# A change to a kernel

A Trainium2 kernel in raw Bass. Each change is traced through the code before it is run; then its result is given, and at the end why.

## The inputs

From the reference program:

~~~python
kernel_name = 'mk_macaron_d2_jaxref_r4_4fc705'
~~~

The reference program's inputs, by name, type and shape:

~~~text
L0_attn_x: float32 [4, 1024, 256]
L0_attn_Wqkv: float32 [768, 256]
L0_attn_bqkv: float32 [768]
L0_attn_Wpre: float32 [16, 16]
L0_attn_Wpost: float32 [16, 16]
L0_attn_Wout: float32 [256, 256]
L0_attn_bout: float32 [256]
L0_ffn_Wr: float32 [256, 8]
L0_ffn_br: float32 [8]
L0_ffn_W_up: float32 [4, 256, 682]
L0_ffn_b_up: float32 [4, 682]
L0_ffn_W_down: float32 [8, 682, 256]
L0_ffn_b_down: float32 [8, 256]
L1_attn_w_qkv: float32 [256, 768]
L1_attn_proj_matrix: float32 [16, 16, 64]
L1_attn_w_out: float32 [256, 256]
L1_attn_b_out: float32 [256]
L1_ffn_W_r: float32 [256, 256]
L1_ffn_W_k: float32 [256, 256]
L1_ffn_W_v: float32 [256, 256]
L1_ffn_mu_r: float32 [256]
L1_ffn_mu_k: float32 [256]
~~~

## The kernel

This version passes the check below. Parts that the changes do not touch are left out, as marked.

~~~python
import math
from contextlib import ExitStack, contextmanager
import concourse.bass as bass
from concourse import mybir
P = 128
ALU = mybir.AluOpType
ACT = mybir.ActivationFunctionType
F32 = mybir.dt.float32
BF16 = mybir.dt.bfloat16
I32 = mybir.dt.int32
AX_X = mybir.AxisListType.X
BATCH, SEQ, DIM = 4, 1024, 256
KC = DIM // P
TILES = BATCH * SEQ // P
CHUNK = 512
CT = CHUNK // P
# ... lines 17 to 30 left out
    def sem(n):
        taken.append(nc.alloc_semaphore(name=f"{name}_{n}"))
        return taken[-1]
# ... lines 34 to 37 left out
    def __init__(self, nc, g, sem, x_in=None):
# ... lines 39 to 72 left out
        sb = lambda n, s, d=F32: ctx.enter_context(nc.sbuf_tensor(n, s, d))
# ... lines 74 to 82 left out
        sem = ctx.enter_context(stage_semaphores(nc, "out"))
# ... lines 84 to 92 left out
def channel_mix(nc, g, name, w_r, w_k, w_v, mu_r, mu_k, x_in=None):
    with ExitStack() as ctx:
        sb = lambda n, s, d=F32: ctx.enter_context(nc.sbuf_tensor(f"{name}_{n}", s, d))
        ps = lambda n, s: ctx.enter_context(nc.psum_tensor(f"{name}_{n}", s, F32))
        sem = ctx.enter_context(stage_semaphores(nc, name))
# ... lines 98 to 104 left out
        gate = sb("gate", [P, CT, DIM])
# ... lines 106 to 108 left out
        psT = ps("psT", [P, KC, CHUNK])
# ... lines 110 to 144 left out
        def _(dve):
            def normalise(n):
                for t in range(CT):
                    tile = n * CT + t
                    last = nc.vector.tensor_scalar(
                        xn[:, t, :], g.x[:, bass.ds(tile, 1), :].rearrange("p a d -> p (a d)"),
                        g.aggr[:, bass.ds(tile, 1), 0], g.rstd[:, bass.ds(tile, 1)], ALU.subtract, ALU.mult)
# ... lines 152 to 159 left out
            def step(n, slot, left):
# ... lines 161 to 163 left out
                if left >= 2:
                    dve.wait_ge(transposed, n + 2)
                    normalise(n + 2)
                if left >= 1:
# ... lines 168 to 171 left out
                nc.vector.scalar_tensor_tensor(delta[:, slot], psV[:, :, :], 0.5, gate[:, :, :], ALU.mult, ALU.mult).then_inc(delta_ready, 1)
# ... lines 173 to 183 left out
        def _(pool):
            def difference(n, slot):
                pool.wait_ge(xT_ready, n + 2)
                pool.wait_ge(mixed_ready, n + 1)
                nc.gpsimd.tensor_tensor(diff[:, :, :], xT[:, slot, :, 1:CHUNK + 1], xT[:, slot, :, 0:CHUNK], ALU.subtract).then_inc(diff_ready, 1)
            def step(n, slot, left):
# ... lines 190 to 192 left out
                if left >= 1:
# ... lines 194 to 205 left out
        def _(act):
            def copy_transposed(n, slot):
                act.wait_ge(transposed, n + 1)
                act.wait_ge(mixed_ready, n + 1)
                if slot == 0:
                    nc.scalar.copy(xT[:, 1, :, 0:1], psT[:, :, CHUNK - 1:CHUNK])
                nc.scalar.copy(xT[:, slot, :, 1:CHUNK + 1], psT[:, :, :]).then_inc(xT_ready, 1)
            def step(n, slot, left):
                if left >= 1:
# ... lines 215 to 217 left out
                nc.scalar.activation(gate[:, :, :], psR[:, :, :], ACT.Sigmoid).then_inc(gate_ready, 1)
# ... lines 219 to 223 left out
        def _(pe):
            def transposes(n):
                pe.wait_ge(xn_ready, n + 1)
                pe.wait_ge(xT_ready, n + 1)
                for t in range(CT):
                    for c in range(KC):
                        last = nc.tensor.transpose(psT[:, c, t * P:(t + 1) * P], xn[:, t, c * P:(c + 1) * P], g.ident[:, :])
                last.then_inc(transposed, 1)
            def step(n, slot, left):
# ... lines 233 to 237 left out
                if left >= 1:
# ... lines 239 to 267 left out
def talking_heads(nc, g, x_dram, w_qkv, b_qkv, w_pre, w_post, w_post_all, w_out, b_out, cos, sin, same_token):
    with ExitStack() as ctx:
        sb = lambda n, s, d=F32: ctx.enter_context(nc.sbuf_tensor(f"at_{n}", s, d))
        ps = lambda n, s: ctx.enter_context(nc.psum_tensor(f"at_{n}", s, F32))
        sem = ctx.enter_context(stage_semaphores(nc, "at"))
# ... lines 273 to 320 left out
        psT = psO[:, :, :].rearrange("p c i -> p (c i)")
        const_in = sem("const_in")
# ... lines 323 to 368 left out
        def groups(eng, b, step):
            def quad(t, q, left=SLOTS, after_tile=False):
                for slot in range(SLOTS):
                    step(b, t, q * SLOTS + slot, slot, min(left + SLOTS - 1 - slot, SLOTS), after_tile)
# ... lines 373 to 383 left out
            quad(BT - 1, quads - 1, left=0)
        @block.sync
        def _(sp):
# ... lines 387 to 389 left out
            for dst, src in ((wqkv[:, :, :], w_qkv.rearrange("(c p) d -> p c d", p=P)),
# ... lines 391 to 396 left out
                sp.dma_start(dst, src).then_inc(const_in, 16)
            sp.wait_ge(wout_zero, 1)
            for q in range(4):
                own = slice(q * 32 + (q % 2) * HD, q * 32 + (q % 2) * HD + HD)
                sp.dma_start(wout[own], w_out[own]).then_inc(const_in, 16)
# ... lines 402 to 410 left out
        def _(dve):
# ... lines 412 to 415 left out
            def layer_norm(b):
# ... lines 417 to 426 left out
                for t in range(BT):
                    nc.vector.tensor_scalar(xn[:, t, :], x_next[:, t, :], aggr[:, t, 0:1], rstd[:, t:t + 1],
                                            ALU.subtract, ALU.mult).then_inc(xn_ready, 1)
# ... lines 430 to 432 left out
            dve.wait_ge(const_in, 16 * CONSTS)
# ... lines 434 to 445 left out
            nc.vector.scalar_tensor_tensor(wp_lo[:, :], flat_post, rescale[:, 0:1], wp_hi[:, :], ALU.mult, ALU.subtract).then_inc(const_ready, 1)
# ... lines 447 to 460 left out
            def low_p(n, slot):
                dve.wait_ge(p_hi_done, made(n))
                nc.vector.scalar_tensor_tensor(p_lo[:, slot, :], p_full[:, slot, :], rsum[:, slot:slot + 1],
                                               p_hi[:, slot, :], ALU.mult, ALU.subtract).then_inc(p_lo_done, 1)
            def step(b, t, k, slot, left, after_tile):
                n = b * GROUPS + t * TG + k
                ahead = (slot + 2) % SLOTS
                if left >= 2:
                    row_max(n + 2, ahead)
                if left >= 1:
                    low_p(n + 1, (slot + 1) % SLOTS)
                if left >= SLOTS:
                    high_q(b, t * TG + k + SLOTS, slot)
                if left >= 2:
                    row_sum(n + 2, ahead)
            with dve.Fori(0, BATCH) as b:
                def k_low(t):
                    m = b * BT + t
                    dve.wait_ge(qk_copied, m + 1)
                    cols = slice(t * P, (t + 1) * P)
                    nc.vector.tensor_tensor(k_lo[:, :, cols], psT[:, 256:512].rearrange("p (c i) -> p c i", c=KC),
                                            k_hi[:, :, cols].bitcast(F32), ALU.subtract).then_inc(qk_ready, 1)
                for t in range(BT):
# ... lines 484 to 498 left out
                    nc.vector.tensor_tensor(rot[:, :, 0, :], rot[:, :, 0, :], rope_a[:, :, 0, :], ALU.subtract).then_inc(rot_ready, 1)
# ... lines 500 to 522 left out
        def _(pool):
# ... lines 524 to 532 left out
            def build_q(b, k, slot):
# ... lines 534 to 539 left out
                nc.gpsimd.tensor_tensor(q_lo[:, slot], q_full[:, :, :, :].rearrange("p c g i -> p c (g i)"),
                                        q_hi[:, slot].bitcast(F32), ALU.subtract).then_inc(q_built, 1)
            def step(b, t, k, slot, left, after_tile):
                if left >= SLOTS - 1:
# ... lines 544 to 556 left out
        def _(act):
# ... lines 558 to 570 left out
            def copy_a(n, k, half):
                act.wait_ge(mixed_done, n * 2 + half + 1 + 2 * SLOTS)
                nc.scalar.copy(a[:, half * 4:half * 4 + 4, :, bass.ds(k * GI, GI)],
                               psM[:, half, :].rearrange("p (j g i) -> p j g i", j=4, g=HEADS)).then_inc(a_done, 1)
            def copy_o(b, t):
                act.wait_ge(o_done, b * BT + t + 1)
                nc.scalar.copy(oT[:, bass.ds(t, 1), :, :].rearrange("p a c i -> p (a c) i"), psO[:, :, :]).then_inc(oT_ready, 1)
            def step(b, t, k, slot, left, after_tile):
# ... lines 579 to 581 left out
                if left >= 2:
# ... lines 583 to 586 left out
            with act.Fori(0, BATCH) as b:
                def qk_copy(t):
                    m = b * BT + t
                    act.wait_ge(rot_transposed, m + 2)
                    cols = slice(t * P, (t + 1) * P)
                    nc.scalar.copy(qT[:, :, cols], psT[:, 0:256].rearrange("p (c i) -> p c i", c=KC))
                    kps = psT[:, 256:512].rearrange("p (c i) -> p c i", c=KC)
                    nc.scalar.copy(k_bf[:, :, cols], kps)
                    nc.scalar.copy(k_hi[:, :, cols], kps).then_inc(qk_copied, 1)
                def xn_copy(t):
                    m = b * BT + t
                    act.wait_ge(xn_transposed, m + 1)
                    nc.scalar.copy(xnT[:, t % 2], psM[:, t % 2, 0:DIM].rearrange("p (c i) -> p c i", c=KC)).then_inc(xnT_ready, 1)
# ... lines 600 to 612 left out
        def _(pe):
# ... lines 614 to 617 left out
            def logits(n, slot):
                pe.wait_ge(q_built, made(n))
                pe.wait_ge(exp_done, n - 1 + SLOTS)
                for half in range(2):
                    keys = slice(half * 512, half * 512 + 512)
                    k = 0
                    for c in range(KC):
                        for left, right in ((q_hi, k_hi), (q_hi, k_lo), (q_lo, k_bf)):
                            last = nc.tensor.matmul(psL[:, slot % 2, keys], left[:, slot, c, :], right[:, c, keys], start=k == 0, stop=k == 5)
                            k += 1
                last.then_inc(logits_done, 1)
            def mix(n, slot):
                pe.wait_ge(p_lo_done, made(n))
                for half in range(2):
                    pe.wait_ge(a_done, free2(n * 2 + half))
                    for j in range(4):
                        keys = slice(half * 512 + j * P, half * 512 + (j + 1) * P)
# ... lines 635 to 651 left out
            def step(b, t, k, slot, left, after_tile):
                n = b * GROUPS + t * TG + k
                if left >= 2:
# ... lines 655 to 658 left out
            with pe.Fori(0, BATCH) as b:
                def qk_transpose(t):
# ... lines 661 to 667 left out
                    for c in range(2 * KC):
                        last = nc.tensor.transpose(psT[:, c * P:(c + 1) * P], flat[:, c * P:(c + 1) * P], g.ident[:, :])
# ... lines 670 to 714 left out
def linear_attention(nc, g, name, w_qkv, proj, w_out, b_out):
    with ExitStack() as ctx:
        sb = lambda n, s, d=F32: ctx.enter_context(nc.sbuf_tensor(f"{name}_{n}", s, d))
        ps = lambda n, s: ctx.enter_context(nc.psum_tensor(f"{name}_{n}", s, F32))
        sem = ctx.enter_context(stage_semaphores(nc, name))
# ... lines 720 to 741 left out
        psT = ps("psT", [P, KC, CHUNK])
        psQ = ps("psQ", [P, 2, CHUNK])
        psF = ps("psF", [P, FS, CHUNK])
        const_in = sem("const_in")
# ... lines 746 to 781 left out
        def _(sp):
            sp.dma_start(wqkv[:, :, :], w_qkv.rearrange("(c p) d -> p c d", p=P)).then_inc(const_in, 16)
            sp.dma_start(wout[:, :, :], w_out.rearrange("(c p) d -> p c d", p=P)).then_inc(const_in, 16)
            sp.dma_start(bout[:, :], b_out.partition_broadcast(P)).then_inc(const_in, 16)
# ... lines 786 to 795 left out
        def _(dve):
            def layer_norm(b):
                for k in range(BT):
                    t = b * BT + k
                    last = nc.vector.tensor_scalar(
                        xn[:, k, :], g.x[:, bass.ds(t, 1), :].rearrange("p a d -> p (a d)"),
                        g.aggr[:, bass.ds(t, 1), 0], g.rstd[:, bass.ds(t, 1)], ALU.subtract, ALU.mult)
# ... lines 803 to 844 left out
            dve.wait_ge(const_in, 16 * 3)
# ... lines 846 to 869 left out
        def _(act):
# ... lines 871 to 875 left out
            def copy_kvT(b, half):
                act.wait_ge(kvT_done, b * 2 + (half + 1))
                nc.scalar.copy(kvT[0:QUAD * V1, 2 * half:2 * half + 2, :], psQ[0:QUAD * V1, half, :].rearrange("p (g f) -> p g f", g=2)).then_inc(kvT_ready, 1)
                act.wait_ge(kvT_ready, b * 2 + (half + 1))
                act.sem_inc(slot_free[half], 1)
            def copy_qkv(b, h):
                act.wait_ge(transposed, b * HB + (h + 1))
                nc.scalar.copy(xT[:, :, :], psT[:, :, :]).then_inc(xT_ready, 1)
                act.wait_ge(xT_ready, b * HB + (h + 1))
                act.sem_inc(psT_free, 1)
                for k in range(6):
# ... lines 887 to 895 left out
                    nc.scalar.copy(into, source).then_inc(qkv_ready, 1)
                    act.wait_ge(qkv_ready, b * QKV_UNITS + (u + 1))
                    act.sem_inc(slot_free[u % 2], 1)
            def copy_kv(b):
                act.wait_ge(kv_transposed, b + 1)
                for m in range(2):
                    rows, cols = slice(m * FEAT, (m + 1) * FEAT), slice(m * HD, (m + 1) * HD)
                    for k in range(2):
                        lo = (2 * k + m) * V1
                        source = psT[rows, :, 0:4 * QUAD * V1].rearrange("p a (j v) -> p a j v", v=QUAD * V1)[:, :, k::2, :]
                        pick = lambda a: a[rows, :, cols].rearrange("p (a j) v -> p a j v", a=2)[:, :, k::2, :]
                        nc.scalar.copy(pick(kv), source[:, :, :, lo:lo + HD]).then_inc(kv_ready, 1)
                        nc.scalar.copy(pick(k_sum), source[:, :, :, lo + HD:lo + V1].broadcast_to([FEAT, 2, 2, HD])).then_inc(kv_ready, 1)
# ... lines 909 to 936 left out
        def _(pe):
# ... lines 938 to 948 left out
            def qkv(b, h, used):
# ... lines 950 to 952 left out
                for t in range(CT):
                    for c in range(KC):
                        last = nc.tensor.transpose(psT[:, c, t * P:(t + 1) * P], xn[:, h * CT + t, c * P:(c + 1) * P], g.ident[:, :])
# ... lines 956 to 969 left out
            def body(b, more):
# ... lines 971 to 985 left out
                for pair in range(PAIRS):
                    group, k = divmod(pair, 2)
                    lo = (pair % 4) * QUAD * V1
                    last = nc.tensor.transpose(psT[:, pair // 4, lo:lo + QUAD * V1], kvT[0:QUAD * V1, group, k * P:(k + 1) * P], g.ident[0:QUAD * V1, 0:QUAD * V1])
                last.then_inc(kv_transposed, 1)
                pe.wait_ge(kv_ready, b * 8 + 8)
                for o in range(O_UNITS):
                    h, c = divmod(o, KC)
                    pe.wait_ge(psF_free, b * F_USES + (UNITS + 2 * o + 2 if o else UNITS + FS))
                    for part, left in ((1, k_sum), (0, kv)):
                        for q in range(4):
                            last = nc.tensor.matmul(psF[q * 32:(q + 1) * 32, (UNITS + 2 * o + part) % FS, :], left[:, c * 4 + q, :],
# ... lines 998 to 1009 left out
            pe.wait_ge(const_in, 16 * 3)
# ... lines 1011 to 1014 left out
EXPERTS = 8
PER_GROUP = 2
FFN = int(DIM * 4 * (2.0 / 3.0))
FB = (FFN + P - 1) // P
FLAST = FFN - (FB - 1) * P
CAPACITY = TILES * P // EXPERTS
EC = CAPACITY // P
ROW = DIM + EXPERTS
BLOCKED = 4096.0
def route(nc, g, name, w_r, b_r, rows_dram, tri, seg, tok_p, tok_t, x_in, copies):
    with ExitStack() as ctx:
        sb = lambda n, s, d=F32: ctx.enter_context(nc.sbuf_tensor(f"{name}_{n}", s, d))
        ps = lambda n, s: ctx.enter_context(nc.psum_tensor(f"{name}_{n}", s, F32))
        sem = ctx.enter_context(stage_semaphores(nc, name))
# ... lines 1029 to 1051 left out
        before = sb("before", [P, 2, EXPERTS, TILES])
# ... lines 1053 to 1055 left out
        psT = ps("psT", [P, 2, 4, KC, P])
# ... lines 1057 to 1059 left out
        const_in = sem("const_in")
# ... lines 1061 to 1084 left out
        def _(sp):
            norm.load(sp)
            for dst, src in ((wr[:, :, :], w_r.rearrange("(c p) e -> p c e", p=P)), (br[:, :], b_r.partition_broadcast(P)),
# ... lines 1088 to 1090 left out
                sp.dma_start(dst, src).then_inc(const_in, 16)
# ... lines 1092 to 1100 left out
        def _(dve):
            norm.statistics(dve)
            dve.wait_ge(const_in, 16 * 6)
            nc.vector.tensor_copy(tri_bf[:, :], tri_sb[:, :]).then_inc(const_ready, 1)
            nc.vector.memset(ones_bf[:, :], 1.0).then_inc(const_ready, 1)
            with dve.Fori(0, TILES // 4) as i:
                for k in range(4):
                    t = i * 4 + k
                    last = nc.vector.tensor_scalar(
                        g.rows[:, bass.ds(t, 1), 0:DIM].rearrange("p a d -> p (a d)"),
                        g.x[:, bass.ds(t, 1), :].rearrange("p a d -> p (a d)"),
                        g.aggr[:, bass.ds(t, 1), 0], g.rstd[:, bass.ds(t, 1)], ALU.subtract, ALU.mult)
# ... lines 1113 to 1117 left out
            nc.vector.tensor_tensor(logit[:, :, :], logit[:, :, :], top[:, :].unsqueeze(2).broadcast_to([P, TILES, EXPERTS]), ALU.subtract).then_inc(shifted, 1)
# ... lines 1119 to 1128 left out
            def keep():
                link(nc.vector.scalar_tensor_tensor(kept[:, :], psC[:, 0:EXPERTS], float(CAPACITY), cand[:, :], ALU.is_ge, ALU.mult))
                link(nc.vector.tensor_tensor(thr[:, :], thr[:, :], kept[:, :], ALU.max))
            with nc.allow_low_precision(reason="counts of at most 32 are exact in bfloat16"):
# ... lines 1133 to 1147 left out
                link(nc.vector.scalar_tensor_tensor(thr[:, :], psC[:, 0:EXPERTS], float(CAPACITY), cand[:, :], ALU.is_ge, ALU.mult))
# ... lines 1149 to 1153 left out
            dve.wait_ge(prefix_done, 1)
            link(nc.vector.tensor_copy(flat(total[:, :, :, :]), psC[:, :]))
            dve.sem_inc(total_ready, 1)
            link(nc.vector.tensor_tensor_scan(flat(running[:, :, :, :]), segment[:, :], flat(total[:, :, :, :]), 0.0, ALU.mult, ALU.add))
            link(nc.vector.tensor_tensor(flat(before[:, :, :, :]), flat(running[:, :, :, :]), flat(total[:, :, :, :]), ALU.subtract))
            dve.wait_ge(prefix_done, 2)
            link(nc.vector.tensor_tensor(flat(before[:, :, :, :]), flat(before[:, :, :, :]), psC[:, :], ALU.add))
            link(nc.vector.tensor_tensor(before[:, 1], before[:, 1], running[:, 0, :, TILES - 1:TILES].broadcast_to([P, EXPERTS, TILES]), ALU.add))
            link(nc.vector.tensor_tensor(before[:, :, :, :], before[:, :, :, :], mask[:, :, :, :], ALU.mult))
            link(nc.vector.tensor_tensor(pos[:, :, :], before[:, 0], before[:, 1], ALU.add))
            link(nc.vector.tensor_tensor(hi[:, :, :], mask[:, 0], mask[:, 1], ALU.add))
            link(nc.vector.tensor_scalar(hi[:, :, :], hi[:, :, :], -BLOCKED, BLOCKED, ALU.mult, ALU.add))
            link(nc.vector.tensor_tensor(pos[:, :, :], pos[:, :, :], hi[:, :, :], ALU.add))
            link(nc.vector.tensor_scalar(hi[:, :, :], pos[:, :, :], float(P), None, ALU.is_ge))
            for k in range(2, EC):
                link(nc.vector.scalar_tensor_tensor(hi[:, :, :], pos[:, :, :], float(k * P), hi[:, :, :], ALU.is_ge, ALU.add))
            link(nc.vector.scalar_tensor_tensor(low[:, :, :], hi[:, :, :], -float(P), pos[:, :, :], ALU.mult, ALU.add))
            for k in range(EC):
                nc.vector.tensor_scalar(values[:, :, :, k, 0], hi[:, :, :], float(k), tokp[:, 0:1], ALU.is_equal, ALU.mult)
                nc.vector.scalar_tensor_tensor(values[:, :, :, k, 1], hi[:, :, :], float(k), tokt[:, :, :], ALU.is_equal, ALU.mult)
        @block.gpsimd
        def _(pool):
            norm.roots(pool)
        @block.scalar
        def _(act):
            def copy_tokens(n):
                act.wait_ge(transposed, n + 1)
                nc.scalar.copy(xT[:, n % 2], psT[:, n % 2]).then_inc(xT_ready, 1)
            copy_tokens(0)
            for n in range(TILES // 4):
                if n + 1 < TILES // 4:
                    copy_tokens(n + 1)
                act.wait_ge(by_expert_done, n + 1)
                if n >= 2:
                    act.wait_ge(routed, n - 1)
                nc.scalar.copy(by_expert[:, n % 2], psE[0:EXPERTS, n % 2]).then_inc(by_expert_ready, 1)
            act.wait_ge(shifted, 1)
            nc.scalar.activation(logit[:, :, :], logit[:, :, :], ACT.Exp).then_inc(exp_ready, 1)
        @block.tensor
        def _(pe):
            def transposes(n, slot):
                pe.wait_ge(xn_ready, n + 1)
                for k in range(4):
                    for c in range(KC):
                        last = nc.tensor.transpose(psT[:, slot, k, c, :], g.rows[:, n * 4 + k, c * P:(c + 1) * P], g.ident[:, :])
                last.then_inc(transposed, 1)
            def to_tokens(n):
                pe.wait_ge(by_expert_ready, n + 1)
                for k in range(4):
                    last = nc.tensor.transpose(psR[:, n * 4 + k, :], by_expert[:, n % 2, k, :], g.ident[0:EXPERTS, 0:EXPERTS])
                last.then_inc(routed, 1)
            pe.wait_ge(const_ready, 2)
            pe.wait_ge(copies_done, 1)
            transposes(0, 0)
            for n in range(TILES // 4):
                slot = n % 2
                if n + 1 < TILES // 4:
                    if n >= 1:
                        pe.wait_ge(xT_ready, n)
                    transposes(n + 1, 1 - slot)
                pe.wait_ge(xT_ready, n + 1)
                if n >= 2:
                    pe.wait_ge(by_expert_ready, n - 1)
                for c in range(KC):
                    last = nc.tensor.matmul(psE[0:EXPERTS, slot], wr[:, c, :], xT[:, slot, :, c, :], start=c == 0, stop=c == KC - 1)
                last.then_inc(by_expert_done, 1)
                if n >= 1:
                    to_tokens(n - 1)
            to_tokens(TILES // 4 - 1)
            for k in range(len(EXP_STEPS) + MANTISSA + 1):
                pe.wait_ge(counted, k + 1)
                nc.tensor.matmul(psC[:, 0:EXPERTS], ones_bf[:, :], count[:, :], start=True, stop=True).then_inc(summed, 1)
            pe.wait_ge(masks_ready, 2)
            flat = mask[:, :, :, :].rearrange("p m e t -> p (m e t)")
            nc.tensor.matmul(psC[:, :], ones_bf[:, :], flat, start=True, stop=True).then_inc(prefix_done, 1)
            pe.wait_ge(total_ready, 1)
            nc.tensor.matmul(psC[:, :], tri_bf[:, :], flat, start=True, stop=True).then_inc(prefix_done, 1)
def experts(nc, g, name, x_dram, rows_dram, w_up, b_up, w_down, b_down, iota128):
    with ExitStack() as ctx:
        sb = lambda n, s, d=F32: ctx.enter_context(nc.sbuf_tensor(f"{name}_{n}", s, d))
# ... lines 1234 to 1245 stand in the diff
        number = sb("number", [P, EXPERTS, EC, 2])
        index = sb("index", [P, EXPERTS, EC], I32)
        psI = ps("psI", [P, 2, 512])
        psT = ps("psT", [P, KC, CAPACITY])
        psU = ps("psU", [P, 2, CAPACITY])
        psD = ps("psD", [P, EC, DIM])
        const_in = sem("const_in")
        gathered = [sem(f"gathered{e}") for e in range(EXPERTS)]
        iota_in = sem("iota_in")
        onehot_ready = sem("onehot_ready")
        listed = sem("listed")
        number_ready = sem("number_ready")
        index_ready = sem("index_ready")
# ... lines 1259 to 1265 stand in the diff
        y_bias = sem("y_bias")
        y_ready = sem("y_ready")
        added = sem("added")
        block = ctx.enter_context(nc.Block())
        GROUPS_ = EXPERTS // PER_GROUP
        size = lambda f: P if f < FB - 1 else FLAST
        @block.sync
        def _(sp):
            full = (FB - 1) * P
            sp.dma_start(iota_row[:, :], iota128.partition_broadcast(P)).then_inc(iota_in, 16)
            sp.dma_start(bup[:, 0:FB - 1, :], b_up[0:full, :].rearrange("(f p) g -> p f g", p=P)).then_inc(const_in, 16)
            sp.dma_start(bup[0:FLAST, FB - 1, :], b_up[full:FFN, :]).then_inc(const_in, 16)
# ... lines 1278 to 1289 stand in the diff
        def _(pool):
            for e in range(EXPERTS):
                pool.wait_ge(index_ready, e + 1)
                for k in range(EC):
                    c = e * EC + k
                    nc.gpsimd.indirect_dma_start(
                        rows[:, c, :], None, rows_dram, bass.IndirectOffsetOnAxis(ap=index[:, e, k:k + 1], axis=0)).then_inc(gathered[e], 16)
            for e in range(EXPERTS):
                pool.wait_ge(y_ready, e + 1)
                if e:
                    pool.wait_ge(added, e * EC * 16)
                for k in range(EC):
                    c = e * EC + k
                    nc.gpsimd.indirect_dma_start(
                        x_dram, bass.IndirectOffsetOnAxis(ap=index[:, e, k:k + 1], axis=0), y[:, e % 2, k, :], None,
                        compute_op=ALU.add).then_inc(added, 16)
            pool.wait_ge(added, EXPERTS * EC * 16)
        @block.vector
        def _(dve):
            dve.wait_ge(iota_in, 16)
            def make_index(e):
                dve.wait_ge(listed, e + 1)
                nc.vector.tensor_copy(number[:, e], psI[:, e % 2, 0:EC * 2].rearrange("p (k v) -> p k v", v=2)).then_inc(number_ready, 1)
                dve.wait_ge(number_ready, e + 1)
                nc.vector.scalar_tensor_tensor(index[:, e, :], number[:, e, :, 1], float(P), number[:, e, :, 0],
                                               ALU.mult, ALU.add).then_inc(index_ready, 1)
            for e in range(EXPERTS):
                if e >= 2:
                    dve.wait_ge(listed, e - 1)
                nc.vector.tensor_tensor(onehot[:, e % 2], g.place[:, e, :].unsqueeze(2).broadcast_to([P, TILES, P]),
                                        iota_row[:, :].unsqueeze(1).broadcast_to([P, TILES, P]), ALU.is_equal).then_inc(onehot_ready, 1)
                if e == 0:
                    make_index(0)
                elif e >= 2:
# ... lines 1324 to 1330 stand in the diff
                    dve.wait_ge(added, (e - 1) * EC * 16)
                nc.vector.tensor_tensor(y[:, slot], psD[:, :, :], bdown[:, e, :].unsqueeze(1).broadcast_to([P, EC, DIM]), ALU.add).then_inc(y_bias, 1)
                dve.wait_ge(y_bias, e + 1)
                for k in range(EC):
# ... lines 1335 to 1353 stand in the diff
                pe.wait_ge(onehot_ready, e + 1)
                if e >= 2:
                    pe.wait_ge(number_ready, e - 1)
                for t in range(TILES):
                    last = nc.tensor.matmul(psI[:, e % 2, 0:EC * 2], onehot[:, e % 2, t, :],
                                            g.values[:, e, t].rearrange("p k v -> p (k v)"), start=t == 0, stop=t == TILES - 1)
                last.then_inc(listed, 1)
            def take(e):
                pe.wait_ge(gathered[e], EC * 16)
                if e:
                    pe.wait_ge(rowsT_ready, e)
                for k in range(EC):
                    for c in range(KC):
# ... lines 1367 to 1405 stand in the diff
def moe(nc, g, name, a, x_dram, x_from, rows_dram, copies=()):
    with ExitStack() as ctx:
        g.place = ctx.enter_context(nc.sbuf_tensor(f"{name}_place", [P, EXPERTS, TILES], F32))
        g.values = ctx.enter_context(nc.sbuf_tensor(f"{name}_values", [P, EXPERTS, TILES, EC, 2], BF16))
        with residual(nc, g, name), nc.sbuf_tensor(f"{name}_gather_rows", [P, TILES, ROW], F32) as g.rows:
            route(nc, g, f"{name}_r", a["Wr"], a["br"], rows_dram, a["tri"], a["seg"], a["tok_p"], a["tok_t"], x_from, copies)
        experts(nc, g, f"{name}_x", x_dram, rows_dram, a["W_up"], a["b_up"], a["W_down"], a["b_down"], a["iota"])
def program(nc, a, out):
    with ExitStack() as ctx:
        g = Common()
        g.ident = ctx.enter_context(nc.sbuf_tensor("ident", [P, P], F32))
        x_dram = nc.dram_tensor("x_scratch", [TILES * P, DIM], F32).ap()
        rows_dram = nc.dram_tensor("rows_scratch", [TILES * P, ROW], F32).ap()
        moe(nc, g, "moe1", a, x_dram, a["x"], rows_dram, ((g.ident[:, :], a["ident"]), (x_dram, a["x"])))
        talking_heads(nc, g, x_dram, a["Wqkv"], a["bqkv"], a["Wpre"], a["Wpost"], a["Wpost_all"], a["Wout"], a["bout"], a["cos"], a["sin"], a["same_token"])
        moe(nc, g, "moe2", a, x_dram, x_dram, rows_dram)
        with residual(nc, g, "last"):
            channel_mix(nc, g, "mix1", a["W_r"], a["W_k"], a["W_v"], a["mu_r"], a["mu_k"], x_dram)
            linear_attention(nc, g, "lin", a["w_qkv"], a["proj_matrix"], a["w_out"], a["b_out"])
            channel_mix(nc, g, "mix2", a["W_r"], a["W_k"], a["W_v"], a["mu_r"], a["mu_k"])
            store(nc, g, out)
def kernel(**inputs):
    import numpy as _np
    import concourse.bacc as _bacc
    from concourse import mybir as _mybir
    from concourse.bass_utils import run_bass_kernel_spmd as _run
    f32 = _np.float32
    w = {name: _np.asarray(value) for name, value in inputs.items()}
    inv = (1.0 / f32(10000.0) ** (_np.arange(0, HD, 2, dtype=f32) / f32(HD))).astype(f32)
    angle = (_np.arange(SEQ, dtype=f32)[:, None] * inv[None, :]).astype(f32).astype(_np.float64)
    arrays = {
        "x": w["L0_attn_x"].reshape(BATCH * SEQ, DIM),
        "Wqkv": w["L0_attn_Wqkv"].T,
        "bqkv": w["L0_attn_bqkv"],
        "Wpre": _np.repeat(w["L0_attn_Wpre"].T, HD, axis=0),
        "Wpost": _np.repeat(w["L0_attn_Wpost"].T, GI, axis=0),
        "Wpost_all": w["L0_attn_Wpost"].reshape(-1),
        "Wout": _np.repeat(w["L0_attn_Wout"].T.reshape(OC, HEADS // OC, 1, HD, DIM), 2, axis=2).reshape(OC, P, DIM).transpose(1, 0, 2),
        "bout": w["L0_attn_bout"],
        "cos": _np.cos(angle).astype(f32),
        "sin": _np.sin(angle).astype(f32),
        "same_token": _np.tile(_np.eye(GI, dtype=f32), (HEADS, HEADS)),
        "ident": _np.eye(P, dtype=f32),
        "Wr": w["L0_ffn_Wr"],
        "br": w["L0_ffn_br"],
        "W_up": w["L0_ffn_W_up"],
        "b_up": w["L0_ffn_b_up"].T,
        "W_down": w["L0_ffn_W_down"],
        "b_down": w["L0_ffn_b_down"].reshape(-1),
        "iota": _np.arange(P, dtype=f32),
        "tri": _np.triu(_np.ones((P, P), f32), 1),
        "seg": _np.tile((_np.arange(TILES) > 0).astype(f32), 2 * EXPERTS),
        "tok_p": _np.arange(P, dtype=f32)[:, None],
        "tok_t": _np.tile(_np.arange(TILES, dtype=f32), EXPERTS),
        "w_qkv": w["L1_attn_w_qkv"],
        "proj_matrix": w["L1_attn_proj_matrix"],
        "w_out": w["L1_attn_w_out"],
        "b_out": w["L1_attn_b_out"],
        "W_r": w["L1_ffn_W_r"].T,
        "W_k": w["L1_ffn_W_k"].T,
        "W_v": w["L1_ffn_W_v"].T,
        "mu_r": w["L1_ffn_mu_r"].reshape(KC, P).T,
        "mu_k": w["L1_ffn_mu_k"].reshape(KC, P).T,
    }
    nc = _bacc.Bacc("TRN2", target_bir_lowering=False, num_devices=1)
    feed, args = {}, {}
    for name, array in arrays.items():
        array = _np.ascontiguousarray(array)
        feed[f"in_{name}"] = array
        args[name] = nc.dram_tensor(f"in_{name}", array.shape, _mybir.dt.from_np(array.dtype), kind="ExternalInput").ap()
    out = nc.dram_tensor("out", (BATCH * SEQ, DIM), F32, kind="ExternalOutput").ap()
    program(nc, args, out)
    r = _run(nc, [feed], core_ids=[0])
    return r.results[0]["out"].reshape(BATCH, SEQ, DIM)
~~~

## The check

Each version is built for the chip and then run in the instruction-level simulator with its race detector on. The run must end, and the outputs must be finite and agree with the reference within bounds. A version can fail by a data race, a semaphore race, a deadlock, NaN or inf, wrong values, a read of memory that it has not written, or a refusal by the build. The simulator fills memory that was never written with NaN and refuses most reads of bytes that still belong to an earlier tile.

## Change 1, to the kernel above

~~~diff
--- before.py
+++ after.py
@@ -1234,12 +1234,19 @@
         ps = lambda n, s: ctx.enter_context(nc.psum_tensor(f"{name}_{n}", s, F32))
         sem = ctx.enter_context(stage_semaphores(nc, name))
         rows = sb("rows", [P, EXPERTS * EC, ROW])
-        rowsT = sb("rowsT", [P, KC, CAPACITY])
+        rowsT_hi = sb("rowsT_hi", [P, KC, CAPACITY], F32R)
+        rowsT_lo = sb("rowsT_lo", [P, KC, CAPACITY], F32R)
         wup = sb("wup", [P, KC, FFN])
         bup = sb("bup", [P, FB, EXPERTS // PER_GROUP])
+        wup_hi = sb("wup_hi", [P, KC, FFN], F32R)
+        wup_lo = sb("wup_lo", [P, KC, FFN], F32R)
         wdown = sb("wdown", [P, PER_GROUP, FB, DIM])
+        wdown_hi = sb("wdown_hi", [P, FB, DIM], F32R)
+        wdown_lo = sb("wdown_lo", [P, FB, DIM], F32R)
         bdown = sb("bdown", [P, EXPERTS, DIM])
-        hidden = sb("hidden", [P, 2, FB, CAPACITY])
+        hidden = sb("hidden", [P, 2, CAPACITY])
+        hidden_hi = sb("hidden_hi", [P, 2, FB, CAPACITY], F32R)
+        hidden_lo = sb("hidden_lo", [P, 2, FB, CAPACITY], F32R)
         y = sb("y", [P, 2, EC, DIM])
         iota_row = sb("iota_row", [P, P])
         onehot = sb("onehot", [P, 2, TILES, P], BF16)
@@ -1259,7 +1266,14 @@
         up_in = sem("up_in")
         down_in = [sem(f"down_in{m}") for m in range(PER_GROUP)]
         transposed = sem("transposed")
+        rowsT_high = sem("rowsT_high")
         rowsT_ready = sem("rowsT_ready")
+        up_high = sem("up_high")
+        up_ready = sem("up_ready")
+        down_high = sem("down_high")
+        down_ready = sem("down_ready")
+        hidden_high = sem("hidden_high")
+        hidden_split = sem("hidden_split")
         up_done = sem("up_done")
         hidden_ready = sem("hidden_ready")
         down_done = sem("down_done")
@@ -1278,12 +1292,12 @@
             sp.dma_start(bdown[:, :, :].rearrange("p e d -> p (e d)"), b_down.partition_broadcast(P)).then_inc(const_in, 16)
             for gr in range(GROUPS_):
                 if gr:
-                    sp.wait_ge(up_done, gr * PER_GROUP * FB)
+                    sp.wait_ge(up_ready, gr)
                 sp.dma_start(wup[:, :, :], w_up[gr].rearrange("(c p) f -> p c f", p=P)).then_inc(up_in, 16)
                 for m in range(PER_GROUP):
                     e = gr * PER_GROUP + m
                     if gr:
-                        sp.wait_ge(down_done, e - PER_GROUP + 1)
+                        sp.wait_ge(down_ready, e - PER_GROUP + 1)
                     sp.dma_start(wdown[:, m, 0:FB - 1, :], w_down[e, 0:full, :].rearrange("(f p) d -> p f d", p=P)).then_inc(down_in[m], 16)
                     sp.dma_start(wdown[0:FLAST, m, FB - 1, :], w_down[e, full:FFN, :]).then_inc(down_in[m], 16)
         @block.gpsimd
@@ -1324,7 +1338,30 @@
                     make_index(e - 1)
             make_index(EXPERTS - 1)
             dve.wait_ge(const_in, 48)
-            for e in range(EXPERTS):
+            def low_rows(e):
+                dve.wait_ge(rowsT_high, e + 1)
+                nc.vector.tensor_tensor(rowsT_lo[:, :, :], psT[:, :, :], rowsT_hi[:, :, :].bitcast(F32), ALU.subtract).then_inc(rowsT_ready, 1)
+            def low_up(gr):
+                dve.wait_ge(up_high, gr + 1)
+                nc.vector.tensor_tensor(wup_lo[:, :, :], wup[:, :, :], wup_hi[:, :, :].bitcast(F32), ALU.subtract).then_inc(up_ready, 1)
+            def low_down(e):
+                m = e % PER_GROUP
+                dve.wait_ge(down_high, e + 1)
+                nc.vector.tensor_tensor(wdown_lo[:, 0:FB - 1, :], wdown[:, m, 0:FB - 1, :], wdown_hi[:, 0:FB - 1, :].bitcast(F32), ALU.subtract)
+                nc.vector.tensor_tensor(wdown_lo[0:FLAST, FB - 1, :], wdown[0:FLAST, m, FB - 1, :],
+                                        wdown_hi[0:FLAST, FB - 1, :].bitcast(F32), ALU.subtract).then_inc(down_ready, 1)
+            def split_hidden(e):
+                for f in range(FB):
+                    n = e * FB + f
+                    dve.wait_ge(hidden_ready, n + 1)
+                    if e >= 2 and f == 0:
+                        dve.wait_ge(down_done, e - 1)
+                    part = slice(0, size(f))
+                    nc.vector.tensor_copy(hidden_hi[part, e % 2, f, :], hidden[part, n % 2, :]).then_inc(hidden_high, 1)
+                    dve.wait_ge(hidden_high, n + 1)
+                    nc.vector.tensor_tensor(hidden_lo[part, e % 2, f, :], hidden[part, n % 2, :],
+                                            hidden_hi[part, e % 2, f, :].bitcast(F32), ALU.subtract).then_inc(hidden_split, 1)
+            def finish(e):
                 slot = e % 2
                 dve.wait_ge(down_done, e + 1)
                 if e >= 2:
@@ -1335,19 +1372,63 @@
                     c = e * EC + k
                     last = nc.vector.tensor_scalar(y[:, slot, k, :], y[:, slot, k, :], rows[:, c, DIM + e:DIM + e + 1], 0.5, ALU.mult, ALU.mult)
                 last.then_inc(y_ready, 1)
+            low_up(0)
+            low_rows(0)
+            split_hidden(0)
+            low_down(0)
+            low_rows(1)
+            for e in range(EXPERTS):
+                if e + 1 < EXPERTS:
+                    split_hidden(e + 1)
+                if e + 2 < EXPERTS:
+                    if e % PER_GROUP == 0:
+                        low_up(e // PER_GROUP + 1)
+                    low_rows(e + 2)
+                finish(e)
+                if e + 1 < EXPERTS:
+                    low_down(e + 1)
         @block.scalar
         def _(act):
-            act.wait_ge(const_in, 48)
-            for e in range(EXPERTS):
+            def high_rows(e):
                 act.wait_ge(transposed, e + 1)
-                nc.scalar.copy(rowsT[:, :, :], psT[:, :, :]).then_inc(rowsT_ready, 1)
+                if e:
+                    act.wait_ge(up_done, e * FB)
+                nc.scalar.copy(rowsT_hi[:, :, :], psT[:, :, :]).then_inc(rowsT_high, 1)
+            def high_up(gr):
+                act.wait_ge(up_in, (gr + 1) * 16)
+                if gr:
+                    act.wait_ge(up_done, gr * PER_GROUP * FB)
+                nc.scalar.copy(wup_hi[:, :, :], wup[:, :, :]).then_inc(up_high, 1)
+            def high_down(e):
+                m = e % PER_GROUP
+                act.wait_ge(down_in[m], (e // PER_GROUP + 1) * 32)
+                if e:
+                    act.wait_ge(down_done, e)
+                nc.scalar.copy(wdown_hi[:, 0:FB - 1, :], wdown[:, m, 0:FB - 1, :])
+                nc.scalar.copy(wdown_hi[0:FLAST, FB - 1, :], wdown[0:FLAST, m, FB - 1, :]).then_inc(down_high, 1)
+            def gate(e):
                 for f in range(FB):
                     n = e * FB + f
                     act.wait_ge(up_done, n + 1)
-                    if e >= 2 and f == 0:
-                        act.wait_ge(down_done, e - 1)
-                    nc.scalar.activation(hidden[0:size(f), e % 2, f, :], psU[0:size(f), n % 2, :], ACT.Silu,
+                    if n >= 2:
+                        act.wait_ge(hidden_split, n - 1)
+                    nc.scalar.activation(hidden[0:size(f), n % 2, :], psU[0:size(f), n % 2, :], ACT.Silu,
                                          bias=bup[0:size(f), f, e // PER_GROUP:e // PER_GROUP + 1]).then_inc(hidden_ready, 1)
+            act.wait_ge(const_in, 48)
+            high_up(0)
+            high_rows(0)
+            gate(0)
+            high_down(0)
+            high_rows(1)
+            for e in range(EXPERTS):
+                if e + 1 < EXPERTS:
+                    gate(e + 1)
+                if e + 2 < EXPERTS:
+                    if e % PER_GROUP == 0:
+                        high_up(e // PER_GROUP + 1)
+                    high_rows(e + 2)
+                if e + 1 < EXPERTS:
+                    high_down(e + 1)
         @block.tensor
         def _(pe):
             def make_list(e):
@@ -1367,39 +1448,40 @@
                         last = nc.tensor.transpose(psT[:, c, k * P:(k + 1) * P], rows[:, e * EC + k, c * P:(c + 1) * P], g.ident[:, :])
                 last.then_inc(transposed, 1)
             def up(e):
-                pe.wait_ge(up_in, (e // PER_GROUP + 1) * 16)
+                pe.wait_ge(up_ready, e // PER_GROUP + 1)
                 pe.wait_ge(rowsT_ready, e + 1)
                 for f in range(FB):
                     n = e * FB + f
                     if n >= 2:
                         pe.wait_ge(hidden_ready, n - 1)
+                    k = 0
                     for c in range(KC):
-                        last = nc.tensor.matmul(psU[0:size(f), n % 2, :], wup[:, c, f * P:f * P + size(f)], rowsT[:, c, :], start=c == 0, stop=c == KC - 1)
+                        for left, right in ((wup_hi, rowsT_hi), (wup_lo, rowsT_hi), (wup_hi, rowsT_lo)):
+                            last = nc.tensor.matmul(psU[0:size(f), n % 2, :], left[:, c, f * P:f * P + size(f)], right[:, c, :], start=k == 0, stop=k == 3 * KC - 1)
+                            k += 1
                     last.then_inc(up_done, 1)
             def down(e):
-                pe.wait_ge(down_in[e % PER_GROUP], (e // PER_GROUP + 1) * 32)
-                pe.wait_ge(hidden_ready, (e + 1) * FB)
+                pe.wait_ge(down_ready, e + 1)
+                pe.wait_ge(hidden_split, (e + 1) * FB)
                 if e:
                     pe.wait_ge(y_ready, e)
                 for k in range(EC):
+                    i = 0
                     for f in range(FB):
-                        last = nc.tensor.matmul(psD[:, k, :], hidden[0:size(f), e % 2, f, k * P:(k + 1) * P], wdown[0:size(f), e % PER_GROUP, f, :],
-                                                start=f == 0, stop=f == FB - 1)
+                        part = slice(0, size(f))
+                        for left, right in ((hidden_hi, wdown_hi), (hidden_hi, wdown_lo), (hidden_lo, wdown_hi)):
+                            last = nc.tensor.matmul(psD[:, k, :], left[part, e % 2, f, k * P:(k + 1) * P], right[part, f, :],
+                                                    start=i == 0, stop=i == 3 * FB - 1)
+                            i += 1
                 last.then_inc(down_done, 1)
-            make_list(0)
-            make_list(1)
+            for e in range(EXPERTS):
+                make_list(e)
             take(0)
-            make_list(2)
             up(0)
-            make_list(3)
-            make_list(4)
             take(1)
             for e in range(EXPERTS):
                 if e + 1 < EXPERTS:
                     up(e + 1)
-                if e == 0:
-                    for later in range(5, EXPERTS):
-                        make_list(later)
                 if e + 2 < EXPERTS:
                     take(e + 2)
                 down(e)
~~~

### Trace

**Step 1. Hunks in order.**
- Hunk 1: `rowsT` becomes `rowsT_hi/lo`. New `wup_hi/lo`, `wdown_hi/lo` (one slot each) and `hidden_hi/lo` (two slots, FB blocks). `hidden` shrinks to two [P, CAPACITY] blocks.
- Hunk 2: seven semaphores added.
- Hunk 3: SP reloads `wup` on `up_ready` and `wdown` on `down_ready`.
- Hunk 4: DVE gains `low_rows`, `low_up`, `low_down`, `split_hidden`; the old loop body becomes `finish`.
- Hunk 5: those are scheduled on DVE. ACT becomes `high_rows`, `high_up`, `high_down`, `gate`.
- Hunk 6: PE waits on the new semaphores, runs three matmuls per product, and makes all lists first.

**Step 2. Space.** CAPACITY = 512, EC = 4, FFN = 682, FB = 6, FLAST = 42. Bytes per partition: rows 33792, rowsT pair 8192, wup three times 16368, bup 96, wdown plus pair 24576, bdown 8192, hidden 4096, hidden pair 49152, y 8192, iota 512, onehot 16384, number and index 384, place and values 5120, ident 512. The sum is 175568, against about 212992 usable. `residual` and `gather_rows` are closed by the `with` before `experts`. PSUM is untouched: 2+2+2+2 banks.

**Step 3. Is `F32R` a legal name and operand?** Its definition falls in left-out lines. Attention already uses `k_hi[:, :, cols].bitcast(F32)`, written by an ACT copy, with `k_lo` written by a DVE subtract and both fed to matmul, which is the same pattern. Every new matmul operand is an F32R tile written as F32R, so no unrounded fp32 buffer reaches the products. Both operands of each matmul share the type. The definition itself stays unseen.

**Step 4. Do the lists deadlock when made first?** `make_list(2)` needs `number_ready` 1, from `make_index(0)`, which needs `listed` 1. `make_list(3)` needs `number_ready` 2: DVE at e=2 waits `listed` 1, writes onehot 2, then `make_index(1)` waits `listed` 2, already given. `make_list(7)` needs `onehot_ready` 8 and `number_ready` 6. DVE at e=6 ends with `make_index(5)`, and at e=7 waits `listed` 6 only before the onehot. No list waits on anything after `take(0)`. The final `make_index(7)` waits `listed` 8, and DVE then goes on to `const_in`. No cycle here.

**Step 5. First trips.** ACT `high_up(0)` waits `up_in` 16; DVE `low_up(0)` waits `up_high` 1 and gives `up_ready` 1. PE `take(0)` gives `transposed` 1; `high_rows(0)`, then `low_rows(0)` gives `rowsT_ready` 1. `up(0)` runs n=0,1 freely; n=2 waits `hidden_ready` 1. `gate(0)` n=2 waits `hidden_split` 1, which DVE `split_hidden(0)` gives after `hidden_ready` 1 and `hidden_high` 1. Six rounds finish. ACT `high_down(0)` needs `down_in[0]` 32, loaded with no wait at gr=0; `low_down(0)` gives `down_ready` 1. PE `take(1)` waits `rowsT_ready` 1; `high_rows(1)` waits `transposed` 2 and `up_done` 6, both met.

**Step 6. Loop e=0.** `up(1)` needs `rowsT_ready` 2, from `low_rows(1)` in the prologue. `gate(1)` and `split_hidden(1)` alternate as before. SP reloads `wup` on `up_ready` 1; `high_up(1)` waits `up_in` 32 and `up_done` 12. `take(2)` waits `rowsT_ready` 2, then `high_rows(2)`, `low_rows(2)`. `down(0)` has `down_ready` 1 and `hidden_split` 6. `finish(0)` waits `down_done` 1; ACT `high_down(1)` waits the same, and then `low_down(1)`. `down(1)` needs only `down_ready` 2 and `y_ready` 1, both from this trip.

**Step 7. Middle trip e=2.** `split_hidden(3)` waits `down_done` 2; `down(1)` ran in PE's trip 1, before `up(3)`. `high_up(2)` needs `up_in` 48. SP must first pass `down_ready` 1 and 2 for the e=2 and e=3 loads, then `up_ready` 2; all come from earlier trips. `finish(2)` waits `added` 64, which Pool gives after `y_ready` 1.

**Step 8. Last trips.** At e=6 both engines skip rows (8 < 8 fails). `down(6)` needs `down_ready` 7, from trip 5. `high_down(7)` needs `down_done` 7, then `low_down(7)`. At e=7 only `down(7)` and `finish(7)` remain. Groups 1, 2 and 3 are split at e = 0, 2, 4 on both ACT and DVE, so the counts match and nothing hangs.

**Step 9. Overwrites.**
- `rowsT_hi`: `act.wait_ge(up_done, e * FB)`. `rowsT_lo` inherits it through `rowsT_high`.
- `wup_hi/lo`: `up_done, gr * PER_GROUP * FB`, and then `up_high`.
- `wup`: `up_ready` follows both its readers, since `low_up` itself waited for the ACT copy.
- `wdown_hi/lo`: `down_done, e`; `wdown[m]` reload waits `down_ready, e - 1`, which covers expert e-2 in that slot.
- `hidden`: `hidden_split, n - 1` covers n-2 in the same slot, for the DVE copy too, since DVE waited `hidden_high` first.
- `hidden_hi/lo`: `down_done, e - 1` releases expert e-2.
- `psT`: PE's `rowsT_ready, e` follows both readers. ACT and DVE never read its banks together, as `low_rows` waits `rowsT_high`.
- `psU`: `hidden_ready, n - 1`. `psD`: `y_ready, e`.

**Step 10. Can one increment vouch for two instructions?** `high_down` and `low_down` increment only on the second. The Trainium skill calls the ACT and DVE queues strict FIFO, but warns that a DVE result needs a semaphore for a following read. Here the readers are on other engines and wait on the later instruction's completion, so this is issue-ordered work of one engine. The second write is also the much smaller tail, starting after the first. This is the least firm closure.

**Step 11. Unwritten bytes.** Block 5 of `wdown_hi/lo` is written on 0:42 and read by `part` = 0:42. `hidden_hi/lo` use the same `part`. `wup_hi` covers all 682 columns. `rowsT` is whole.

**Step 12. Accumulation and values.** Up: k runs 0..5 with stop at 3*KC-1 = 5. Down: i runs 0..17 with stop at 3*FB-1 = 17. Two k groups of `psD` share a bank, and the Trainium skill's PSUM page says `first_mm` clears the bank's bits; group k has ended before k+1 starts, so no sum is lost. The dropped lo·lo product is tiny. Bias index and scaling by 0.5 are unchanged. DVE's two-SBUF-input operands all start at partition 0.

**Step 13. Weighing.** No count or order failed. The riskiest new access is the single-slot `wdown_hi` rewrite, closed by `act.wait_ge(down_done, e)`. Residual doubts are the unseen `F32R` definition and the paired increments. The forecast is a pass.

Verdict before the run: it passes the check (chance of passing: 86 in 100).

### Result

The version passed the check.

## Why change 1 passed

A near version deadlocked:

~~~text
DeadlockException: Deadlock detected!
simulate(): machine quiescent with 19 timeline(s) still parked — deadlock:
  core 0 I-1194: parked on SemWait { wait: SyncWait { sync_type: semaphore, id: 111, ant_name: Some("moe1_x_listed"), wait_mode: sem_ge_imm, wait_value: Some(4), wait_reg: None }, receive_overhead_ns: 7 }
  core 0 I-1536: parked on SemWait { wait: SyncWait { sync_type: semaphore, id: 126, ant_name: Some("moe1_x_up_done"), wait_mode: sem_ge_imm, wait_value: Some(1), wait_reg: None }, receive_overhead_ns: 8 }
[cut]
~~~

From that version to this one:

~~~diff
--- before.py
+++ after.py
@@ -1475,18 +1475,12 @@
                             i += 1
                 last.then_inc(down_done, 1)
-            make_list(0)
-            make_list(1)
+            for e in range(EXPERTS):
+                make_list(e)
             take(0)
-            make_list(2)
             up(0)
-            make_list(3)
-            make_list(4)
             take(1)
             for e in range(EXPERTS):
                 if e + 1 < EXPERTS:
                     up(e + 1)
-                if e == 0:
-                    for later in range(5, EXPERTS):
-                        make_list(later)
                 if e + 2 < EXPERTS:
                     take(e + 2)
~~~

The fragile place is the order of lists and `up(0)` on PE. Change 1 makes `up(0)` begin with `pe.wait_ge(up_ready, e // PER_GROUP + 1)`. `up_ready` comes from `low_up(0)`, which DVE issues only after its whole index loop and `make_index(EXPERTS - 1)`. Every list must therefore be issued by PE before `up(0)`. The lines `for e in range(EXPERTS):` / `make_list(e)` ahead of `take(0)` do that: DVE can reach `listed` 8 without anything from `up`.

The near version issued only lists 0, 1 and 2 before `up(0)`, so `listed` stopped at 3. DVE at e=4 passes `listed` 3, then `make_index(3)` waits for 4. That matches I-1194, parked on `moe1_x_listed` at 4. PE is then held in `up(0)` on `up_ready` 1, which DVE cannot give. I-1536, on `moe1_x_up_done` at 1, is likely ACT's `gate(0)`, downstream of the stalled PE. The printed part of the message does not show PE's own wait; it follows from the code.

In the passing kernel the mixed order was safe: `up(0)` waited on `up_in`, a DMA, and on `rowsT_ready`, given by ACT. Neither needed the later DVE indices.

The deciding rule comes from the code: an in-order engine must not wait for a result that another engine issues after a wait on the first engine's later work.

The trace in hindsight. The forecast was right. Step 4 decided it, by carrying the list handshake through `make_list(7)` and the final wait on `listed` 8; step 5 adds that `up(0)` then gets `up_ready` 1 from `low_up(0)`. It did not state that the old order would have hung.

Step 6 is false in "`down(1)` needs only `down_ready` 2 and `y_ready` 1": it also waits `hidden_split` 12, which `split_hidden(1)` gives in the same trip. The other numbers recount, 175568 bytes included.

Step 3 rested on the left-out `F32R` definition; the pass settles that it builds. Step 10's paired increments passed the race detector; their behaviour on a chip was not run.

To carry over. When a change makes one engine wait on a result that another engine issues after a long loop, list every wait in that loop and check that the first engine issues all the matching work before its new wait.
